# A change to a kernel

A Trainium2 kernel in raw Bass. Each change is traced through the code before it is run; then its result is given, and at the end why.

## The inputs

From the reference program:

~~~python
kernel_name = 'mk_vit_tower_d2_tok_img1024_r4_3e6fa6'
~~~

The reference program's inputs, by name, type and shape:

~~~text
x: float32 [16, 3, 112, 112]
L0_tok_W: float32 [256, 768]
L0_attn_Wq: float32 [256, 256]
L0_attn_Wk: float32 [256, 256]
L0_attn_Wv: float32 [256, 256]
L0_attn_Wb: float32 [256, 4]
L0_attn_conv_q: float32 [4, 256]
L0_attn_conv_k: float32 [4, 256]
L0_attn_conv_v: float32 [4, 256]
L0_attn_g_rms: float32 [64]
L0_attn_Wo: float32 [256, 256]
L0_attn_ln_g: float32 [256]
L0_attn_ln_b: float32 [256]
L0_ffn_wr: float32 [256, 8]
L0_ffn_br: float32 [8]
L0_ffn_w1: float32 [8, 256, 1024]
L0_ffn_b1: float32 [8, 1024]
L0_ffn_w2: float32 [8, 1024, 256]
L0_ffn_b2: float32 [8, 256]
L1_attn_norm_in_w: float32 [256]
L1_attn_conv_w: float32 [256, 1, 4]
L1_attn_conv_b: float32 [256]
L1_attn_q_w: float32 [256, 1024]
L1_attn_k_w: float32 [256, 1024]
L1_attn_v_w: float32 [256, 1024]
L1_attn_out_w: float32 [1024, 256]
L1_attn_alpha_w: float32 [256, 1024]
L1_attn_alpha_b: float32 [1024]
L1_attn_beta_w: float32 [256, 16]
L1_attn_beta_b: float32 [16]
L1_attn_head_norm_w: float32 [16, 64]
L1_attn_u1_w: float32 [256, 64]
L1_attn_u1_b: float32 [64]
L1_attn_u2_w: float32 [64, 256]
L1_attn_u2_b: float32 [256]
L1_attn_ff_norm_w: float32 [256]
L1_attn_ff_w1: float32 [256, 1024]
L1_attn_ff_w3: float32 [256, 1024]
L1_attn_ff_w2: float32 [1024, 256]
L1_ffn_w1: float32 [1024, 256]
L1_ffn_b1: float32 [1024]
L1_ffn_w2: float32 [256, 1024]
L1_ffn_b2: float32 [256]
~~~

## The kernel

This version passes the check below. Parts that the changes do not touch are left out, as marked.

~~~python
import concourse.bass as bass
from concourse import mybir
from contextlib import ExitStack
F32 = mybir.dt.float32
BF16 = mybir.dt.bfloat16
I32 = mybir.dt.int32
E4M3 = mybir.dt.float8e4
E5M10 = mybir.dt.float16
ALU = mybir.AluOpType
ACT = mybir.ActivationFunctionType
AX = mybir.AxisListType
P = 128
B, T, TP = 16, 49, 64
D, KT = 256, 2
BP, HB = B // 2, B // 2
# ... lines 16 to 18 left out
H0, H1, DH = 4, 16, 64
TAPS = 4
# ... lines 21 to 45 left out
def tower(nc, patches, tok_w, qkv0_w, wo0, small_w, moe_w1, moe_w2, moe_b1, moe_b2, rows, params, consts, masks,
          qka_w, v_w, out_w, u2_w, ff_w13, ff_w2, ffn_w1, ffn_w2, out):
    ctx = ExitStack()
    with ctx:
        def sb(name, cols, dt=F32):
            return ctx.enter_context(nc.sbuf_tensor(name, [P, cols], dt))
        def sem(name):
            return ctx.enter_context(nc.semaphore(name))
# ... lines 54 to 60 left out
        X = sb("X", KT * B * TP)[:, :].rearrange("p (k b t) -> p k b t", k=KT, b=B)
        Y = sb("Y", KT * B * TP)[:, :].rearrange("p (k b t) -> p k b t", k=KT, b=B)
        work = sb("work", 4 * B * TP)
        WK = work[:, :].rearrange("p (s b t) -> p s b t", s=4, b=B)
        XC, SQ = WK[:, 0:2], WK[:, 2:4]
        sd = sb("sd", 2 * HN)[:, :].rearrange("p (n b t) -> p n b t", n=2, b=HB)
        ss = sb("ss", B * TP)[:, :].rearrange("p (b t) -> p b t", b=B)
        sys_cols = sb("sys_cols", 2 * 2 * 2 * BL)[:, :].rearrange("p (k c t) -> p k c t", k=2, c=2)
        root = sb("root", 2 * P)
        inv_k, beta_k, beta_kk, q_eps, y_var = [sb(x, P) for x in ("inv_k", "beta_k", "beta_kk", "q_eps", "y_var")]
        beta_tok = sb("beta_tok", P)
# ... lines 72 to 80 left out
        def at(off, n):
            assert off + n <= AR, (off, n)
            return arena[:, off:off + n]
        PS = ctx.enter_context(nc.psum_tensor("PS", [P, 8, 512], F32))
        def bank(i, p=slice(0, P)):
            return PS[p, i, 0:HN].rearrange("p (b t) -> p b t", b=HB)
        def c(name):
            return con[:, CON[name][0]:CON[name][0] + CON[name][1]]
        def mask(name):
            return msk[:, MASK[name][0]:MASK[name][0] + MASK[name][1]]
        def pcol(name, j=0, p=slice(0, P)):
            return par[p, PAR[name][0] + j:PAR[name][0] + j + 1]
        def half(x, n, t0=0):
            if len(x.shape) == 3:
                return x[:, HB * n:HB * n + HB, t0:t0 + T]
            return x[:, :, HB * n:HB * n + HB, t0:t0 + T]
        def over(x, k):
            return x.unsqueeze(1).broadcast_to([x.shape[0], k] + list(x.shape[1:]))
        wb0 = small[:, 0:8].rearrange("p (k n) -> p k n", k=2)
# ... lines 100 to 104 left out
        TW = at(4704, PK * D).rearrange("p (k n) -> p k n", k=PK)
        QW = at(6240, KT * 3 * D).rearrange("p (k n) -> p k n", k=KT)
        TS0 = at(0, BL * (2 * BL + 39))
        WO0 = at(7776, KT * D).rearrange("p (k n) -> p k n", k=KT)
        CV = at(8288, 6 * B * 52).rearrange("p (j b t) -> p j b t", j=6, b=B)
        D0 = at(8288, H0 * BP * DH).rearrange("p (h b v) -> p h b v", h=H0, b=BP)
        OT0 = at(8288 + 2048, KT * B * T).rearrange("p (k b t) -> p k b t", k=KT, b=B)
        KQ = at(13280, 4 * B * TP).rearrange("p (g c b t) -> p g c b t", g=2, c=2, b=B)
        VF = at(17376, 2 * B * TP).rearrange("p (g b t) -> p g b t", g=2, b=B)
# ... lines 114 to 119 stand in the diff
        XS = at(19648, NT * D).rearrange("p (s n) -> p s n", s=NT)
        XT = at(4864, 2 * KT * P).rearrange("p (s k n) -> p s k n", s=2, k=KT)
        G = at(5376, 2 * FT * P).rearrange("p (s f n) -> p s f n", s=2, f=FT)
        YS = at(7424, 2 * D).rearrange("p (s n) -> p s n", s=2)
        YG = at(8288, BP * D).rearrange("p (b n) -> p b n", b=BP)
        NW = 4
        MW = [at(o, 4096) for o in (24608, 28704, 10400, 14496)]
        MW1 = [w[:, 0:2048].rearrange("p (k n) -> p k n", k=KT) for w in MW]
        MW2 = [w[:, 2048:4096].rearrange("p (f n) -> p f n", f=FT) for w in MW]
        MB1 = [at(18592 + 8 * i, 8) for i in range(NW)]
        MB2 = [at(18592 + 8 * NW + D * i, D) for i in range(NW)]
        ZR = at(24608, NT * D)
# ... lines 132 to 139 left out
        TAP1 = at(32868, TAPS * P).rearrange("p (j n) -> p j n", j=TAPS)
# ... lines 141 to 161 left out
        loads = {n: sem("loaded_" + n) for n in (
            "patches0", "patches1", "patches2", "patches3", "patches4", "patches5", "consts", "qkv0", "wo0", "v1", "out_w", "ff13", "ff2", "ffn1", "ffn2")}
        w_loaded = [sem(f"expert_loaded{i}") for i in range(NW)]
        g_loaded = [sem(f"heads_loaded{i}") for i in range(2)]
        out_stored = sem("out_stored")
        zeroed = sem("zeroed")
        fill_ready = sem("fill_ready")
# ... lines 169 to 171 left out
        def table_ahead(func):
            nc.scalar.activation(sd[:, 1, HB - 1, T - 1:T], fill[:, 0:1], func)
        class Norm:
            s = {n: sem("norm_" + n) for n in
# ... lines 176 to 178 left out
            twin_rooted, twin_inverted, twin_spread = [sem("twin_" + x) for x in ("rooted", "inverted", "spread")]
# ... lines 180 to 222 left out
            def act(self, act, wait=None):
                for n in range(2):
                    if wait is not None:
                        wait(act, n)
                    if self.center:
                        act.wait_ge(self.s["centred"], self.vc + n + 1)
                    nc.scalar.activation(half(SQ, n), half(XC if self.center else self.src, n),
                                         ACT.Square).then_inc(self.s["squared"], 1)
                for n in range(2):
                    act.wait_ge(self.s["var_summed"], self.v + n + 1)
                    if self.twin:
                        nc.scalar.activation(self.twin_quarters[n],
                                             PS[:, 2 + n, 0:2 * T].rearrange("p (b t) -> p b t", b=2), ACT.Sqrt,
                                             bias=c("eps11"), scale=1.0 + 1e-6).then_inc(self.twin_rooted, 1)
# ... lines 237 to 239 left out
            def dve_center(self, dve):
                if self.center:
                    for n in range(2):
                        dve.wait_ge(self.s["mean_summed"], self.vc + n + 1)
# ... lines 244 to 252 left out
            def dve(self, dve):
                self.dve_center(dve)
                self.dve_invert(dve)
                for n in range(2):
                    nc.vector.tensor_tensor(half(self.dst, n), half(XC, n), over(self.spread(dve, n), KT),
                                            ALU.mult).then_inc(self.s["done"], 1)
        def conv(dve, dst, src, name, c0, bias, s, base):
            nc.vector.tensor_scalar(dst, src[:, :, 3:52], pcol(name, c0 + 3), bias, ALU.mult,
                                    *(() if bias is None else (ALU.add,))).then_inc(s, 1)
            for i, j in enumerate((2, 1, 0)):
                dve.wait_ge(s, base + i + 1)
                nc.vector.scalar_tensor_tensor(dst, src[:, :, j:j + T], pcol(name, c0 + j), dst,
                                               ALU.mult, ALU.add).then_inc(s, 1)
        class Delta:
# ... lines 267 to 293 left out
            def wait(self, eng, name, value):
                eng.wait_ge(self.s[name], self.before.get(name, 0) + value)
# ... lines 296 to 307 left out
            def n_lengths(self):
                return 5 + (self.root_add is not None)
            def pe_sums(self, pe, bank_):
                for m_ in range(4):
                    m = nc.tensor.transpose(PS[:, bank_, m_ * P:(m_ + 1) * P],
                                            ss[:, 2 * m_:2 * m_ + 2].rearrange("p b t -> p (b t)"), c("ident"))
                m.then_inc(self.s["sums_turned"], 1)
            def pe_cols(self, pe, bank_):
                self.wait(pe, "lengths", self.n_lengths)
                nc.tensor.transpose(PS[0:self.S, bank_, 0:P], beta_kk[:, 0:self.S], c("ident"))
                nc.tensor.transpose(PS[0:self.S, bank_, P:2 * P], beta_k[:, 0:self.S], c("ident")) \
# ... lines 319 to 326 left out
            def dve_lengths(self, dve):
                S = self.S
                r = root[:, 0:2 * S].rearrange("p (k n) -> p k n", k=2)
                self.wait(dve, "rooted", 2)
                steps = [] if self.root_add is None else [
                    lambda: nc.vector.tensor_scalar(r, r, self.root_add, None, ALU.add)]
                steps += [
                    lambda: nc.vector.scalar_tensor_tensor(q_eps[:, 0:S], r[:, 0], self.eps, r[:, 0],
                                                           ALU.mult, ALU.mult),
                    lambda: nc.vector.reciprocal(inv_k[:, 0:S], r[:, 1]),
                    lambda: nc.vector.tensor_tensor(beta_k[:, 0:S], beta_tok[:, 0:S], inv_k[:, 0:S], ALU.mult),
                    lambda: nc.vector.tensor_tensor(beta_kk[:, 0:S], beta_k[:, 0:S], inv_k[:, 0:S], ALU.mult),
                    lambda: nc.vector.tensor_scalar(inv_k[:, 0:S], inv_k[:, 0:S], c("second"), None, ALU.mult)]
                for i, step in enumerate(steps):
                    if i:
                        self.wait(dve, "lengths", i)
                    step().then_inc(self.s["lengths"], 1)
# ... lines 344 to 386 left out
            def pe_out(self, pe, ahead=None):
                S = self.S
                for g, (t0, t1) in enumerate(GROUPS):
                    if ahead is not None:
                        ahead(g)
                    self.wait(pe, "step", 2 * (t1 - 1))
                    if g >= 2:
                        self.wait(pe, "u_kept", 2 * (g - 1))
                    for k in range(2):
                        for r in range(t1 - t0):
                            m = nc.tensor.transpose(PS[:, 2 * (g % 2) + k, r * S:(r + 1) * S],
                                                    self.window(t0 + r, k), c("ident")[0:S, 0:S])
                    m.then_inc(self.s["turned_out"], 1)
            def act_roots(self, act, bank_):
                S = self.S
                self.wait(act, "sums_turned", 1)
                for i in range(2):
                    nc.scalar.activation(
                        root[:, i * S:(i + 1) * S].rearrange("p (h n m) -> p n m h", h=self.nh, n=2),
                        PS[:, bank_, :].rearrange("p (m k n h) -> p k n m h", m=4, k=2, n=2)[:, i, :, :, 0:self.nh],
                        ACT.Sqrt, bias=self.root_bias).then_inc(self.s["rooted"], 1)
# ... lines 408 to 428 left out
            def pe_apply(self, pe, between=None):
# ... lines 430 to 518 left out
            def act_apply(self, act, between=None):
                for i in range(self.nh + 8):
                    if between is not None:
                        between(i)
                    if i < self.nh:
                        self.wait(act, "d1_mm", i + 1)
                        nc.scalar.activation(self.D[:, i], PS[:, i % 2, :].rearrange("p (b v) -> p b v", b=BP),
                                             ACT.Copy).then_inc(self.s["d1_kept"], 1)
                    if 3 <= i < self.nh + 3 and (i - 3) % 2 == 0:
                        self.keep_delta(act, lambda o, i: nc.scalar.activation(o, i, ACT.Copy), i - 3)
                    h = i - 5
                    if 0 <= h < self.nh and h % 2 == 0:
                        self.keep_out(act, lambda o, i: nc.scalar.activation(o, i, ACT.Copy), h)
                    h = i - 6
                    if 0 <= h < self.nh and h % 2:
                        g = h // 2
                        self.kept(act, "out", h - 1)
                        self.kept(act, "out", h)
                        if g >= 3:
                            self.wait(act, "y_step", 2 * (g - 3) + 1)
                        nc.scalar.activation(self.squares(g).rearrange("p (b n) -> p b n", b=BP),
                                             self.W[:, :, g * P:(g + 1) * P], ACT.Square) \
                            .then_inc(self.s["squared"], 1)
                    h = i - 8
                    if 0 <= h < self.nh and h % 2:
                        self.act_root(act, h // 2)
                    if 0 <= i - self.nh - 2 < self.EARLY:
                        self.keep_turned(act, i - self.nh - 2)
                for j in range(self.EARLY, self.nh // 2):
                    self.keep_turned(act, j)
            def keep_turned(self, act, j):
                for q_ in range(2):
                    self.wait(act, "y_turned", 2 * j + q_ + 1)
                    nc.scalar.activation(
                        self.OT[:, j, 8 * q_:8 * q_ + 8, :],
                        PS[:, 2 * (j % 2) + q_, :].rearrange("p (b t) -> p b t", t=TP)[:, :, 0:T],
                        ACT.Copy, scale=self.gain(j)).then_inc(self.s["y_kept"], 1)
            def act_root(self, act, g):
                self.wait(act, "y_step", 2 * g + 2)
                v = y_var[:, g * 2 * BP:(g + 1) * 2 * BP]
                nc.scalar.activation(v, v, ACT.Sqrt).then_inc(self.s["y_rooted"], 1)
            def dve_apply(self, dve):
                for i in range(1, self.nh + 9):
                    h = i - 1
                    if h < self.nh:
# ... lines 564 to 566 left out
                        nc.vector.tensor_tensor(
                            self.ZT[h % 2], PS[:, 2 + h % 2, :].rearrange("p (b v) -> p b v", b=BP),
                            inv_k[:, h * BP:(h + 1) * BP].unsqueeze(2).broadcast_to([P, BP, DH]),
                            ALU.mult).then_inc(self.s["z_kept"], 1)
# ... lines 571 to 576 left out
                    if 0 <= h < self.nh and h % 2:
# ... lines 578 to 580 left out
                        nc.vector.tensor_reduce(v, self.squares(g).rearrange("p (b h v) -> p b h v", b=BP, h=2),
                                                AX.X, ALU.add).then_inc(self.s["y_step"], 1)
# ... lines 583 to 588 left out
            def dve_scale(self, dve, j):
# ... lines 590 to 594 left out
                nc.vector.tensor_tensor(y, y, self.sums(y_var, j).unsqueeze(3).broadcast_to([P, BP, 2, DH]),
                                        ALU.mult).then_inc(self.s["y_done"], 1)
        class WideDelta(Delta):
# ... lines 598 to 613 left out
            def pe_cols(self, pe, bank_):
                self.wait(pe, "lengths", self.n_lengths)
# ... lines 616 to 631 left out
            def dve_cols(self, dve, bank_):
                self.wait(dve, "cols_turned", 1)
                self.cols = sys_cols.rearrange("p k c t -> p (k c t)")[:, 0:2 * BL].rearrange("p (i t) -> p i t", i=2)
                nc.vector.tensor_copy(self.cols, PS[:, bank_, 0:2 * BL].rearrange("p (i t) -> p i t", i=2)) \
                    .then_inc(self.s["lengths"], 1)
            def dve_solve(self, dve):
                self.wait(dve, "lengths", self.n_lengths + 1)
                nj = BL - 1
                for n, t in enumerate((slice(1, self.HALF), slice(self.HALF, BL))):
# ... lines 641 to 643 left out
                    nc.vector.tensor_tensor(
                        self.NSw[:, t, 0:nj],
                        PS[:, n, a:a + rows_ * BL].rearrange("p (t j) -> p t j", j=BL)[:, :, 0:nj],
                        self.cols[:, 0, t].unsqueeze(2).broadcast_to([P, rows_, nj]), ALU.mult) \
                        .then_inc(self.s["rows_in"], 1)
                self.wait(dve, "unit", 1)
                nc.vector.tensor_copy(TS0[:, BL::self.WROW + 1], self.cols[:, 1]).then_inc(self.s["lengths"], 1)
                self.wait(dve, "rows_in", 2)
                self.wait(dve, "lengths", self.n_lengths + 2)
                for i in range(BL - 1):
                    n = BL - 1 - i
                    tmp = work[:, 0:n * (i + 1)].rearrange("p (t j) -> p t j", t=n)
                    if i:
                        self.wait(dve, "step", 2 * i)
                    nc.vector.tensor_tensor(
                        tmp, self.NSw[:, i + 1:BL, i:i + 1].broadcast_to([P, n, i + 1]),
                        self.TSw[:, i:i + 1, BL:BL + i + 1].broadcast_to([P, n, i + 1]), ALU.mult) \
                        .then_inc(self.s["step"], 1)
# ... lines 662 to 670 stand in the diff
                    for r in range(t1 - t0):
                        for cc in range(2):
                            for k in range(2):
                                t = t0 + r
                                if BL * k + t < T:
                                    o, q_, _ = self.block(cc, k)
                                    m = nc.tensor.matmul(PS[q_, 2 * (g % 2) + k, r * S:(r + 1) * S],
                                                         self.TSw[o, t, BL * (1 - k):BL * (1 - k) + TP],
                                                         c("ident")[o, o], start=True, stop=True)
                    m.then_inc(self.s["turned_out"], 1)
# ... lines 681 to 689 stand in the diff
                       lambda j: pcol("g_rms"), WO0)
        wo_kept = sem("wo_kept")
        ln_b = Norm(Y, Y, "eps5")
        aff, res0 = sem("ln_affine"), sem("residual0")
        ln_c = Norm(H, X, "eps5")
        sc_mm, sc_step, ranks_mm, x_turned, x_kept, cleared, scattered = [sem("route_" + x) for x in (
            "scores", "step", "ranks", "turned", "x_kept", "cleared", "scattered")]
        gathered = [sem(f"answers_gathered{i}") for i in range(BP // 2)]
        stored = [sem(f"answers_stored{i}") for i in range(2)]
        xs_loaded = [sem(f"rows_loaded{i}") for i in range(NT)]
        xt_mm, xt_kept, up_mm, gelu, down_mm, y_kept, y_turned, moe_res = [
            sem("moe_" + x) for x in ("rows_turned", "rows_kept", "up", "gelu", "down", "kept",
                                      "turned", "res")]
        ln_d = Norm(H, X, "eps5", twin=True)
        cvw, conv1, silu1 = sem("conv1_in"), sem("conv1"), sem("silu1")
        taps_ready, conv1_mm = sem("taps_ready"), sem("conv1_mm")
        b1_mm, b1_added, b1_kept, v1_mm, v1_kept = sem("beta1_mm"), sem("beta1_added"), sem("beta1_kept"), sem("v1_mm"), sem("v1_kept")
        g_mm, g_copied, g_kept, g_sum, ss_kept = [sem("g_" + x) for x in ("mm", "copied", "kept", "summed", "sums_kept")]
        lv_mm, lv_kept, lv_act, lv_moving, lv_keys, lv_ends = [
            sem("level_" + x) for x in ("mm", "kept", "kept_act", "moving", "keys", "ends")]
        delta1 = Delta(delta0, H1, A1, PT1, W1, U1, D1, OT1, NS1, TS1, 0.0, 1e-6, 1e-6,
                       lambda j: pcol("head_norm", j), OW)
        gate_mm, gate_act = sem("gate_mm"), sem("gate_act")
        ow_kept = sem("ow_kept")
        rms_ff = Norm(X, None, "eps6", center=False)
        rff = sem("rms_ff_out")
        ff_mm, ff_silu, ff_g, ff_down, ff_res = [sem("ff_" + x) for x in ("mm", "silu", "gated", "down", "res")]
# ... lines 717 to 722 stand in the diff
            return x[:, :, 1:T].rearrange("p b (n two i) -> p b n two i", two=2, i=h)
        def later(x, h):
            if h == 32:
                return x[:, :, 17:T].unsqueeze(2)
            if h == 16:
                return x[:, :, 1:T].rearrange("p c (n i) -> p c n i", i=h)[:, :, 0:3:2]
            return x[:, :, 1:T].rearrange("p c (n two i) -> p c n two i", two=2, i=h)[:, :, :, 1]
        def slots_of(h):
# ... lines 731 to 748 left out
        def place_of(part):
            return {gk: i for i, gk in enumerate([gk for gk in order if part(*gk)])}
# ... lines 751 to 776 left out
        def pick(g):
            o = CON["pick"][0] + 30 - 2 * g
            return con[:, o:o + 32]
        def lengths_rows(cc, n):
            return slice(32 * (2 * cc + n), 32 * (2 * cc + n) + 32)
# ... lines 782 to 822 left out
        def keep_answers(dve, j):
# ... lines 824 to 826 left out
            nc.vector.tensor_tensor(YS[:, j % 2], PS[:, 2 + j % 2, 0:D], MB2[j % NW], ALU.add).then_inc(y_kept, 1)
        block = ctx.enter_context(nc.Block())
        @block.sync
        def _(sp):
            for i in range(PK):
                k = slice(i, i + 1)
                sp.dma_start(TW[:, k], tok_w[:, k]).then_inc(loads[f"patches{i}"], 16)
                sp.dma_start(XP[:, k], patches[:, k]).then_inc(loads[f"patches{i}"], 16)
            for dst, src in ((par[:, :], params), (con[:, :], consts), (msk[:, :], masks),
                             (small[:, :], small_w), (u2[:, :], u2_w), (row[:, :], rows)):
                sp.dma_start(dst, src).then_inc(loads["consts"], 16)
            sp.dma_start(QW, qkv0_w).then_inc(loads["qkv0"], 16)
            sp.dma_start(WO0, wo0).then_inc(loads["wo0"], 16)
            sp.wait_ge(zeroed, 1)
            sp.dma_start(by_expert[0:NT * P].rearrange("(j p) n -> p j n", p=P),
                         ZR.rearrange("p (j n) -> p j n", j=NT)).then_inc(cleared, 16)
# ... lines 843 to 845 left out
            sp.wait_ge(cleared, 16)
# ... lines 847 to 870 left out
            sp.dma_start(OW, out_w).then_inc(loads["out_w"], 16)
            sp.wait_ge(g_sum, FT)
            sp.dma_start(VW, v_w).then_inc(loads["v1"], 16)
            delta1.wait(sp, "out_mm", H1)
            sp.dma_start(FW13, ff_w13).then_inc(loads["ff13"], 16)
            sp.dma_start(FW2, ff_w2).then_inc(loads["ff2"], 16)
            sp.dma_start(LW1, ffn_w1).then_inc(loads["ffn1"], 16)
            sp.dma_start(LW2, ffn_w2).then_inc(loads["ffn2"], 16)
            for v in range(4):
                k, n = v // 2, v % 2
                sp.wait_ge(fin, v + 1)
                sp.dma_start(out[k * P:(k + 1) * P].rearrange("d b t -> d (b t)")[:, n * HN:(n + 1) * HN],
                             RES[:, k, HB * n:HB * n + HB].rearrange("p b t -> p (b t)")).then_inc(out_stored, 16)
            sp.wait_ge(out_stored, 64)
        @block.gpsimd
        def _(pool):
            nc.gpsimd.memset(ZR, 0.0).then_inc(zeroed, 1)
            for x in (CV, KQ, VF):
# ... lines 889 to 897 stand in the diff
                nc.gpsimd.tensor_tensor(TAP1[:, j], c("ident"), pcol("conv_w", TAPS + j).broadcast_to([P, P]),
                                        ALU.mult).then_inc(taps_ready, 1)
            pool.wait_ge(sc_step, N_ROUTE)
            pool.wait_ge(cleared, 16)
            for b in range(BP):
                pool.wait_ge(x_kept, b + 1)
                pool.indirect_dma_start(by_expert, bass.IndirectOffsetOnAxis(scatter_row[:, b:b + 1], 0),
# ... lines 905 to 912 left out
            nc.gpsimd.memset(at(0, H1 * BP * 2 * T), 0.0).then_inc(zeroed, 1)
            def older_keys(g, k):
# ... lines 915 to 923 left out
                if h == 32:
                    nc.gpsimd.tensor_tensor(K[:, :, 0:1], K[:, :, 0:1], ends[:, :, 16:17], ALU.mult).then_inc(lv_keys, 1)
# ... lines 926 to 931 left out
                else:
                    end = end.broadcast_to([P, B, n, q])
                nc.gpsimd.tensor_tensor(older, older, end, ALU.mult).then_inc(lv_keys, 1)
                pool.wait_ge(lv_keys, keys_of[g, k] + 1)
                e0, e1 = eb[:, :, :, 0, q - 1], eb[:, :, :, 1, q - 1]
                nc.gpsimd.tensor_tensor(e1, e1, e0, ALU.mult).then_inc(lv_ends, 1)
# ... lines 938 to 947 left out
            delta1.pool_apply(pool)
        @block.scalar
        def _(act):
            act.wait_ge(fill_ready, 2)
            table_ahead(ACT.Sqrt)
            act.wait_ge(loads["consts"], 96)
            for i, u in enumerate((0, 2, 1, 3)):
# ... lines 955 to 981 stand in the diff
            for b in range(BP):
                act.wait_ge(x_turned, b + 1)
                nc.scalar.activation(XTOK[:, b], PS[:, b % 4, 0:D], ACT.Copy).then_inc(x_kept, 1)
            for j in range(NT):
                act.wait_ge(w_loaded[j % NW], 64 * (j // NW + 1))
                if j >= 2:
                    act.wait_ge(down_mm, j - 1)
# ... lines 989 to 993 left out
            table_ahead(ACT.Sqrt)
            ln_d.act(act)
            for n in range(2):
                act.wait_ge(conv1_mm, n + 1)
                nc.scalar.activation(half(Y[:, 1], n), bank(4 + 3 * n), ACT.Silu, bias=pcol("conv_b", 1)).then_inc(silu1, 1)
                act.wait_ge(conv1, TAPS * (n + 1))
                nc.scalar.activation(half(Y[:, 0], n), half(Y[:, 0], n), ACT.Silu).then_inc(silu1, 1)
            act.wait_ge(Norm.s["done"], ln_d.vc + 2)
            def keep_value(u):
                b, n = u // 2, u % 2
                act.wait_ge(v1_mm, u + 1)
                nc.scalar.activation(W1[:, b, n * 512:(n + 1) * 512], PS[:, value_bank(u), :], ACT.Copy).then_inc(v1_kept, 1)
            def keep_piece(g, u):
                cc, n = u // 2, u % 2
                dst = (KQ_SET[g % NSET][:, 1], K_SET[g % NSET], DECAY_SET[g % NSET])[cc]
                src = bank(piece[g, u] % 3)
# ... lines 1010 to 1015 left out
                if cc < 2:
                    nc.scalar.activation(half(dst, n), src, ACT.Copy).then_inc(g_copied, 1)
                    nc.scalar.activation(half(WK[:, 2 * (g % 2) + cc], n), src, ACT.Square).then_inc(g_kept, 1)
                else:
                    nc.scalar.activation(half(dst, n), src, ACT.Sigmoid, bias=pcol("alpha_b", g)).then_inc(g_kept, 1)
# ... lines 1021 to 1039 left out
            for tau in range(N_STEPS):
# ... lines 1041 to 1049 left out
                if tau == TURNED:
                    act.wait_ge(b1_added, 1)
                    nc.scalar.activation(beta_tok[:, :], beta_tok[:, :], ACT.Sigmoid).then_inc(b1_kept, 1)
                    delta1.act_roots(act, 3)
                if tau == TURNED + 1:
                    for n in range(2):
                        act.wait_ge(gate_mm, n + 1)
                        nc.scalar.activation(sd[0:DH, n], bank(1 + n, slice(0, DH)), ACT.Silu,
                                             bias=pcol("u1_b", 0, slice(0, DH))).then_inc(gate_act, 1)
                if 0 <= tau - TURNED - 1 < V_TAIL:
                    keep_value(tau - TURNED - 1)
            def keep_gate(u):
                act.wait_ge(gate_mm, 3 + u)
                nc.scalar.activation(half(Y[:, u // 2], u % 2), bank(4 + u), ACT.Sigmoid,
                                     bias=pcol("u2_b", u // 2)).then_inc(gate_act, 1)
# ... lines 1065 to 1088 left out
            table_ahead(ACT.Sqrt)
            ln_e.act(act)
            for f in range(FT):
# ... lines 1092 to 1094 left out
                nc.scalar.activation(HQ[:, f % 4].rearrange("p (n x) -> p n x", n=2),
                                     PS[:, 4 + 2 * (f % 2):6 + 2 * (f % 2), 0:HN], ACT.Relu,
                                     bias=pcol("ffn_b1", f), saturate=False).then_inc(l_quant, 1)
            act.wait_ge(bq_step, 2)
            for v in range(4):
                k, n = v // 2, v % 2
                act.wait_ge(l_down, FT + v)
                nc.scalar.activation(YQ[:, k, HB * n:HB * n + HB], bank(v), ACT.Identity,
                                     bias=pcol("ffn_b2", k)).then_inc(l_kept, 1)
        @block.tensor
        def _(pe):
            pe.wait_ge(fill_ready, 2)
            spin(16, 7)
            for k in range(PK):
                pe.wait_ge(loads[f"patches{k}"], 32)
                for u in (0, 2, 1, 3):
                    m = nc.tensor.matmul(PS[:, u, 0:HN], TW[:, k, (u // 2) * P:(u // 2 + 1) * P],
                                         XP[:, k, (u % 2) * HN:(u % 2) * HN + HN], start=(k == 0), stop=(k == PK - 1))
                    if k == PK - 1:
                        m.then_inc(tok_mm, 1)
# ... lines 1115 to 1157 stand in the diff
                    r = slice(DH * hd, DH * hd + DH)
                    for b in range(8):
                        bb = 8 * q_ + b
                        m = nc.tensor.matmul(
                            PS[TP * (b % 2):TP * (b % 2) + TP, 2 * (u % 2) + hd,
# ... lines 1163 to 1175 stand in the diff
            ln_c.pe(pe, wait_half(res0, 1, 2), 7, 16)
            pe.wait_ge(Norm.s["done"], ln_c.vc + 2)
            for b in range(BP):
                for k in range(KT):
                    m = nc.tensor.matmul(PS[:, 4, b * E:(b + 1) * E],
                                         X[:, k, 2 * b:2 * b + 2].rearrange("p b t -> p (b t)"), wr[:, k],
                                         start=(k == 0), stop=(k == KT - 1))
            m.then_inc(sc_mm, 1)
            for b in range(BP):
                if b >= 4:
                    pe.wait_ge(x_kept, b - 3)
                for k in range(KT):
                    m = nc.tensor.transpose(PS[:, b % 4, k * P:(k + 1) * P],
                                            X[:, k, 2 * b:2 * b + 2].rearrange("p b t -> p (b t)"), c("ident"))
                m.then_inc(x_turned, 1)
            pe.wait_ge(sc_step, 7)
            for i, name in enumerate(("upto_rows", "ones")):
# ... lines 1193 to 1196 left out
            def turn(j):
# ... lines 1198 to 1200 left out
                for k in range(KT):
                    m = nc.tensor.transpose(PS[:, j % 2, k * P:(k + 1) * P], XS[:, j, k * P:(k + 1) * P], c("ident"))
# ... lines 1203 to 1239 left out
                    m = nc.tensor.transpose(PS[:, 4 + b % 4, k * P:(k + 1) * P], YG[:, b, k * P:(k + 1) * P], c("ident"))
                m.then_inc(y_turned, 1)
            ln_d.pe(pe, wait_half(moe_res, BP // 2, BP), 0, 0)
            pe.wait_ge(taps_ready, TAPS)
# ... lines 1244 to 1259 left out
            def lengths(g):
# ... lines 1261 to 1306 left out
            for tau in range(N_STEPS):
# ... lines 1308 to 1324 left out
                if tau == TURNED:
                    pe.wait_ge(Norm.s["done"], ln_d.vc + 2)
# ... lines 1327 to 1336 left out
                if 0 <= tau - TURNED - 1 < V_TAIL:
                    pe.wait_ge(loads["v1"], 16)
# ... lines 1339 to 1346 left out
            for g in range(delta1.NGI):
                if g == 3:
                    delta1.wait(pe, "lengths", delta1.n_lengths + 1)
# ... lines 1350 to 1355 left out
            def ahead(g):
                o = V_TAIL + sum(V_AHEAD[:g])
                for u in range(o, o + V_AHEAD[g]):
                    value(u)
                if g == 5:
                    pe.wait_ge(v1_kept, 2 * BP)
                    pe.wait_ge(gate_act, 2)
                    gate(0)
                    gate(1)
                if g == 6:
                    gate(2)
# ... lines 1367 to 1371 left out
            pe.wait_ge(loads["out_w"], 16)
            delta1.pe_apply(pe, gate_between)
            rms_ff.pe(pe, None, 0, 28)
            pe.wait_ge(loads["ff13"], 16)
# ... lines 1376 to 1393 left out
            pe.wait_ge(loads["ff2"], 16)
# ... lines 1395 to 1400 left out
            pe.wait_ge(loads["ffn1"], 16)
            pe.wait_ge(wq_kept, 1)
            pe.wait_ge(Norm.s["done"], ln_e.vc + 2)
            def l_up(f):
                if f >= 2:
                    pe.wait_ge(l_quant, f - 1)
                for n in range(2):
                    for k in range(KT):
                        m = nc.tensor.matmul(bank(4 + 2 * (f % 2) + n), LW1[:, k, f * P:(f + 1) * P],
                                             half(X[:, k], n), start=(k == 0), stop=(k == KT - 1))
# ... lines 1411 to 1421 left out
                    l_up(f)
                if f >= 2:
                    l_dn(f - 2)
        @block.vector
        def _(dve):
            nc.vector.memset(PS[:, :, HN:512], 0.0).then_inc(fill_ready, 1)
            nc.vector.memset(fill, 0.0).then_inc(fill_ready, 1)
# ... lines 1429 to 1445 stand in the diff
                for cc, (dst, name) in enumerate(((A0, "strict"), (PT0, "upto"))):
# ... lines 1447 to 1452 stand in the diff
            delta0.dve_apply(dve)
            for i, u in enumerate((0, 2, 1, 3)):
                delta0.wait(dve, "proj_mm", i + 1)
                nc.vector.tensor_tensor(half(Y[:, u // 2], u % 2), bank(4 + u), half(X[:, u // 2], u % 2), ALU.add) \
                    .then_inc(wo_kept, 1)
            ln_b.dve(dve)
            for n in range(2):
                for k in range(KT):
                    y = half(Y[:, k], n)
                    dve.wait_ge(Norm.s["done"], ln_b.vc + n + 1)
                    nc.vector.tensor_scalar(y, y, pcol("ln_g", k), pcol("ln_b", k), ALU.mult, ALU.add).then_inc(aff, 1)
                dve.wait_ge(aff, 2 * (n + 1))
                nc.vector.tensor_tensor(half(H, n), half(H, n), half(Y, n), ALU.add).then_inc(res0, 1)
            ln_c.dve(dve)
            dve.wait_ge(sc_mm, 1)
            for i, step in enumerate(route):
# ... lines 1469 to 1473 left out
            for j in range(NT):
# ... lines 1475 to 1477 left out
                nc.vector.tensor_copy(XT[:, j % 2].rearrange("p k n -> p (k n)"), PS[:, j % 2, 0:D]).then_inc(xt_kept, 1)
# ... lines 1479 to 1482 left out
            for b in range(BP):
                dve.wait_ge(y_turned, b + 1)
                h = H[:, :, 2 * b:2 * b + 2, 0:T]
                nc.vector.tensor_tensor(
                    h, h, PS[:, 4 + b % 4, 0:D].rearrange("p (k c t) -> p k c t", k=KT, c=2)[:, :, :, 0:T],
                    ALU.add).then_inc(moe_res, 1)
            nc.vector.memset(XP1[:, :, :, 0:3], 0.0).then_inc(cvw, 1)
            ln_d.dve_center(dve)
            for n in range(2):
                dve.wait_ge(Norm.twin_rooted, n + 1)
                nc.vector.reciprocal(ln_d.twin_quarters[n], ln_d.twin_quarters[n]).then_inc(Norm.twin_inverted, 1)
            ln_d.dve_invert(dve)
            def conv1_in(n, k):
                dve.wait_ge(Norm.twin_spread, n + 1)
                nc.vector.scalar_tensor_tensor(XP1[:, k, HB * n:HB * n + HB, 3:52], half(XC[:, k], n),
                                               pcol("norm_in", k), bank(n), ALU.mult, ALU.mult).then_inc(cvw, 1)
# ... lines 1499 to 1507 left out
            for n in range(2):
                nc.vector.tensor_tensor(half(X, n), half(XC, n), over(ln_d.spread(dve, n), KT),
                                        ALU.mult).then_inc(Norm.s["done"], 1)
            dve.wait_ge(zeroed, 10)
# ... lines 1512 to 1530 left out
            def later_moving(g, k):
# ... lines 1532 to 1537 left out
                if h == 32:
                    v = moving[:, :, :, 33:T]
                    nc.vector.tensor_tensor(v, v, over(ends[:, :, 32:33].broadcast_to([P, B, 16]), 2),
                                            ALU.mult).then_inc(lv_moving, 1)
                elif h == 2:
                    v = moving[:, :, :, 2:T:2]
                    nc.vector.tensor_tensor(v, v, over(ends[:, :, 1:T:2], 2), ALU.mult).then_inc(lv_moving, 1)
# ... lines 1545 to 1550 left out
            for tau in range(N_STEPS):
# ... lines 1552 to 1562 left out
                if tau == TURNED - 1:
                    dve.wait_ge(g_sum, FT)
                    nc.vector.tensor_copy(ss[:, 0:HB, 0:T], bank(3)).then_inc(ss_kept, 1)
                if tau == TURNED:
                    dve.wait_ge(b1_mm, 1)
                    nc.vector.tensor_tensor(beta_tok[:, :].rearrange("p (h b) -> p h b", h=H1),
                                            PS[:, 0, 0:P].rearrange("p (b h) -> p h b", h=H1),
                                            bb_rows.unsqueeze(2).broadcast_to([P, H1, BP]), ALU.add).then_inc(b1_added, 1)
# ... lines 1571 to 1577 left out
            for i, u in enumerate((0, 2, 1, 3)):
                k, n = u // 2, u % 2
                delta1.wait(dve, "proj_mm", i + 1)
                nc.vector.tensor_tensor(half(Y[:, k], n), half(Y[:, k], n), bank(4 + u), ALU.mult).then_inc(ow_kept, 1)
# ... lines 1582 to 1585 left out
            for n in range(2):
                scale = rms_ff.spread(dve, n)
                for k in range(KT):
                    nc.vector.scalar_tensor_tensor(half(SQ[:, k], n), half(X[:, k], n), pcol("ff_norm", k),
                                                   scale, ALU.mult, ALU.mult).then_inc(rff, 1)
# ... lines 1591 to 1657 left out
def kernel(**inputs):
# ... lines 1659 to 1665 left out
    conv = lambda w: w.T.reshape(KT, P, TAPS).transpose(1, 0, 2).reshape(P, KT * TAPS)
# ... lines 1667 to 1679 left out
    consts, masks = _constants(np)
# ... lines 1681 to 1685 left out
        "wo0": _tiles(np, a["L0_attn_Wo"], KT), "small_w": small,
# ... lines 1687 to 1707 left out
~~~

## The check

Each version is built for the chip and then run in the instruction-level simulator with its race detector on. The run must end, and the outputs must be finite and agree with the reference within bounds. A version can fail by a data race, a semaphore race, a deadlock, NaN or inf, wrong values, a read of memory that it has not written, or a refusal by the build. The simulator fills memory that was never written with NaN and refuses most reads of bytes that still belong to an earlier tile.

## Change 1, to the kernel above

~~~diff
--- before.py
+++ after.py
@@ -114,6 +114,8 @@
         NS0 = at(28704, BL * BL)
         U0 = at(31300, H0 * BP * T).rearrange("p (h b t) -> p h b t", h=H0, b=BP)
         W0 = at(19424, BP * D).rearrange("p (b n) -> p b n", b=BP)
+        TAP0 = at(29400, TAPS * P).rearrange("p (j n) -> p j n", j=TAPS)
+        WB0 = at(29400 + TAPS * P, KT * 32).rearrange("p (k n) -> p k n", k=KT)
         A0 = at(21472, H0 * BP * T).rearrange("p (h b t) -> p h b t", h=H0, b=BP)
         PT0 = at(23040, H0 * BP * T).rearrange("p (h b t) -> p h b t", h=H0, b=BP)
         XTOK = at(0, BP * D).rearrange("p (b n) -> p b n", b=BP)
@@ -662,9 +664,10 @@
                     self.wait(dve, "step", 2 * i + 1)
                     rows_ = self.TSw[:, i + 1:BL, BL:BL + i + 1]
                     nc.vector.tensor_tensor(rows_, rows_, tmp, ALU.subtract).then_inc(self.s["step"], 1)
-            def pe_out(self, pe):
+            def pe_out(self, pe, ahead):
                 S = self.S
                 for g, (t0, t1) in enumerate(GROUPS):
+                    ahead(g)
                     self.wait(pe, "step", 2 * (t1 - 1))
                     if g >= 2:
                         self.wait(pe, "u_kept", 2 * (g - 1))
@@ -681,9 +684,10 @@
         tok_mm, tok_kept = sem("tok_mm"), sem("tok_kept")
         ln_a = Norm(H, X, "eps5")
         proj0, proj0_kept = sem("proj0"), sem("proj0_kept")
-        beta0_mm, beta0_kept = sem("beta0_mm"), sem("beta0_kept")
+        beta0_kept = sem("beta0_kept")
         conv0, silu0 = sem("conv0"), sem("silu0")
         qk_sq, qk_sum, qk_done = [sem("qk0_" + x) for x in ("squared", "summed", "kept")]
+        taps0_ready, conv0_mm = sem("taps0_ready"), sem("conv0_mm")
         v0_turned, v0_kept = sem("v0_turned"), sem("v0_kept")
         pairs0_mm, pairs0_kept = sem("pairs0_mm"), sem("pairs0_kept")
         delta0 = WideDelta(None, H0, A0, PT0, W0, U0, D0, OT0, None, None, c("eps6"), None, 1e-5,
@@ -717,6 +721,12 @@
         ln_e = Norm(H, X, "eps5")
         wq_kept, bq_step, l_mm, l_quant, l_down, l_kept, fin = [
             sem("ffn_" + x) for x in ("wq", "bq", "mm", "quantized", "down", "kept", "fin")]
+        heads0 = (0, 2, 1, 3, 4, 5)
+        convolved0 = [KQ[:, 0, 1], KQ[:, 1, 1], KQ[:, 0, 0], KQ[:, 1, 0], VF[:, 0], VF[:, 1]]
+        def tap0(j, i):
+            return pcol(("convq", "convk", "convv")[j // 2], TAPS * (j % 2) + i)
+        def proj0_bank(u):
+            return 4 + u % 4 if u < 10 else (4, 7)[u - 10]
         def wait_half(s, *values):
             return lambda eng, n: eng.wait_ge(s, values[n])
         def blocks(x, h):
@@ -889,9 +899,14 @@
                 nc.gpsimd.memset(x, 0.0).then_inc(zeroed, 1)
             for x in (X, Y, ss, A0, PT0):
                 nc.gpsimd.memset(x, 0.0).then_inc(zeroed, 1)
-            pool.wait_ge(proj0, 12)
-            pool.wait_ge(cleared, 16)
-            pool.wait_ge(qk_sum, 1)
+            pool.wait_ge(loads["consts"], 96)
+            nc.gpsimd.memset(WB0, 0.0).then_inc(taps0_ready, 1)
+            for j in range(TAPS):
+                nc.gpsimd.tensor_tensor(TAP0[:, j], c("ident"), tap0(5, j).broadcast_to([P, P]),
+                                        ALU.mult).then_inc(taps0_ready, 1)
+            pool.wait_ge(taps0_ready, 1)
+            nc.gpsimd.tensor_copy(WB0[:, :, H0:2 * H0], wb0).then_inc(taps0_ready, 1)
+            pool.wait_ge(tok_mm, 4)
             delta0.pool_clear(pool)
             delta0.pool_apply(pool)
             for j in range(TAPS):
@@ -955,27 +970,59 @@
                 act.wait_ge(tok_mm, i + 1)
                 nc.scalar.activation(half(H[:, u // 2], u % 2), bank(u), ACT.Copy).then_inc(tok_kept, 1)
             ln_a.act(act)
-            act.wait_ge(zeroed, 2)
-            for u in range(12):
+            table_ahead(ACT.Silu)
+            act.wait_ge(zeroed, 4)
+            def keep_head0(u):
+                j, b = heads0[u // 2], slice(HB * (u % 2), HB * (u % 2) + HB)
                 act.wait_ge(proj0, u + 1)
-                nc.scalar.activation(CV[:, u // 2, HB * (u % 2):HB * (u % 2) + HB, 3:52], bank(4 + u % 4),
-                                     ACT.Copy).then_inc(proj0_kept, 1)
-            act.wait_ge(beta0_mm, 1)
-            nc.scalar.activation(beta_tok[:, 0:H0 * BP].rearrange("p (h b) -> p h b", h=H0),
-                                 PS[:, 0, 0:H0 * BP].rearrange("p (b h) -> p h b", h=H0), ACT.Sigmoid) \
+                m = nc.scalar.activation(CV[:, j, b, 3:52], bank(proj0_bank(u)), ACT.Copy)
+                if u < 10:
+                    m = nc.scalar.activation(convolved0[j][:, b, 0:T], bank(proj0_bank(u)), ACT.Copy, scale=tap0(j, 3))
+                m.then_inc(proj0_kept, 1)
+            def silu_head0(i):
+                x = convolved0[heads0[i]][:, :, 0:T]
+                act.wait_ge(conv0, 3 * (i + 1))
+                nc.scalar.activation(x, x, ACT.Silu).then_inc(silu0, 1)
+            def square_head0(i):
+                act.wait_ge(silu0, i + 1)
+                nc.scalar.activation(WK[:, heads0[i], :, 0:T], convolved0[heads0[i]][:, :, 0:T], ACT.Square).then_inc(qk_sq, 1)
+            def keep_v0(k):
+                for q_ in range(2):
+                    act.wait_ge(v0_turned, 2 * k + q_ + 1)
+                    nc.scalar.activation(W0[:, 4 * q_:4 * q_ + 4, k * P:(k + 1) * P],
+                                         PS[:, (4, 7)[q_], :].rearrange("p (b n) -> p b n", b=4), ACT.Copy).then_inc(v0_kept, 1)
+            for u in range(6):
+                keep_head0(u)
+            silu_head0(0)
+            keep_head0(6)
+            square_head0(0)
+            keep_head0(7)
+            silu_head0(1)
+            square_head0(1)
+            keep_head0(8)
+            keep_head0(9)
+            for i in (2, 3):
+                silu_head0(i)
+                square_head0(i)
+            silu_head0(4)
+            delta0.act_roots(act, 6)
+            nc.scalar.activation(
+                beta_tok[:, 0:H0 * BP].rearrange("p (h n m) -> p n m h", h=H0, n=2),
+                PS[:, 6, :].rearrange("p (m k n h) -> p k n m h", m=4, k=2, n=2)[:, 0, :, :, H0:2 * H0], ACT.Sigmoid) \
                 .then_inc(beta0_kept, 1)
-            dst0 = [KQ[:, 0, 1], KQ[:, 1, 1], KQ[:, 0, 0], KQ[:, 1, 0], VF[:, 0], VF[:, 1]]
-            for j in range(6):
-                act.wait_ge(conv0, 4 * (j + 1))
-                x = dst0[j][:, :, 0:T]
-                nc.scalar.activation(x, x, ACT.Silu).then_inc(silu0, 1)
-                if j < 4:
-                    act.wait_ge(silu0, j + 1)
-                    nc.scalar.activation(WK[:, j, :, 0:T], x, ACT.Square).then_inc(qk_sq, 1)
-            delta0.act_roots(act, 4)
+            keep_v0(0)
             delta0.act_mask(act)
+            keep_head0(10)
+            keep_head0(11)
+            for n in range(2):
+                act.wait_ge(conv0_mm, n + 1)
+                nc.scalar.activation(VF[:, 1, HB * n:HB * n + HB, 0:T], bank(5 + n), ACT.Silu).then_inc(silu0, 1)
+            table_ahead(ACT.Sqrt)
             for g in range(delta0.NGO):
+                if g == 4:
+                    keep_v0(1)
                 delta0.act_out(act, g)
+            delta0.act_apply(act)
             delta0.act_apply(act)
             ln_b.act(act)
             ln_c.act(act)
@@ -1115,43 +1162,19 @@
             pe.wait_ge(loads["consts"], 96)
             ln_a.pe(pe, wait_half(tok_kept, 2, 4), 7, 0)
             pe.wait_ge(loads["qkv0"], 16)
-            for u in range(12):
-                j, n = u // 2, u % 2
-                pe.wait_ge(Norm.s["done"], ln_a.vc + n + 1)
+            def project0(u):
+                j, n = heads0[u // 2], u % 2
+                if u < 2:
+                    pe.wait_ge(Norm.s["done"], ln_a.vc + n + 1)
                 if u >= 4:
-                    pe.wait_ge(proj0_kept, u - 3)
+                    pe.wait_ge(proj0_kept, min(u - 3, 6))
                 for k in range(KT):
-                    m = nc.tensor.matmul(bank(4 + u % 4), QW[:, k, j * P:(j + 1) * P], half(X[:, k], n),
+                    m = nc.tensor.matmul(bank(proj0_bank(u)), QW[:, k, j * P:(j + 1) * P], half(X[:, k], n),
                                          start=(k == 0), stop=(k == KT - 1))
                 m.then_inc(proj0, 1)
-            pe.wait_ge(zeroed, 9)
-            for b in range(BP):
-                for k in range(KT):
-                    m = nc.tensor.matmul(PS[:, 0, b * H0:(b + 1) * H0],
-                                         X[:, k, 2 * b:2 * b + 2].rearrange("p b t -> p (b t)"), wb0[:, k],
-                                         start=(k == 0), stop=(k == KT - 1))
-            m.then_inc(beta0_mm, 1)
-            pe.wait_ge(proj0_kept, 12)
-            pe.wait_ge(qk_sq, 4)
-            for g in range(2):
-                for cc in range(2):
-                    for n in range(2):
-                        m = nc.tensor.matmul(bank(4, lengths_rows(cc, n)), pick(g), half(WK[:, 2 * cc + g], n),
-                                             start=(g == 0), stop=(g == 1))
-            m.then_inc(qk_sum, 1)
-            pe.wait_ge(silu0, 6)
-            pe.wait_ge(beta0_kept, 1)
-            for b in range(BP):
-                if b >= 4:
-                    pe.wait_ge(v0_kept, b - 3)
-                for k in range(KT):
-                    m = nc.tensor.transpose(PS[:, b % 4, k * P:(k + 1) * P],
-                                            VF[:, k, 2 * b:2 * b + 2].rearrange("p b t -> p (b t)"), c("ident"))
-                m.then_inc(v0_turned, 1)
-            pe.wait_ge(qk_done, 1)
-            pe.wait_ge(v0_kept, 8)
-            for u in range(4):
+            def pairs0(u):
                 g, q_ = u // 2, u % 2
+                pe.wait_ge(silu0, 2 * (g + 1))
                 if u >= 2:
                     pe.wait_ge(pairs0_kept, 2 * (u - 1))
                 for hd in range(2):
@@ -1163,13 +1186,61 @@
                                (b // 2) * 2 * T:(b // 2 + 1) * 2 * T],
                             KQ[r, g, 0, bb, :], KQ[r, g, :, bb, 0:T], start=True, stop=True)
                 m.then_inc(pairs0_mm, 1)
+            def turn_v0(k):
+                for q_ in range(2):
+                    for b in range(4):
+                        m = nc.tensor.transpose(PS[:, (4, 7)[q_], b * P:(b + 1) * P],
+                                                VF[:, k, 8 * q_ + 2 * b:8 * q_ + 2 * b + 2].rearrange("p b t -> p (b t)"),
+                                                c("ident"))
+                    m.then_inc(v0_turned, 1)
+            for u in range(10):
+                project0(u)
+            pe.wait_ge(zeroed, 9)
+            for u in range(2):
+                pairs0(u)
+            pe.wait_ge(taps0_ready, 2 + TAPS)
+            pe.wait_ge(proj0_kept, 8)
+            for k in range(KT):
+                for n in range(2):
+                    nc.tensor.matmul(bank(6, lengths_rows(0, n)), WB0[:, k], half(X[:, k], n), start=(k == 0), stop=False)
+            pe.wait_ge(qk_sq, 4)
+            for g in range(2):
+                for cc in range(2):
+                    for n in range(2):
+                        m = nc.tensor.matmul(bank(6, lengths_rows(cc, n)), pick(g), half(WK[:, 2 * cc + g], n),
+                                             start=(cc == 1 and g == 0), stop=(g == 1))
+            m.then_inc(qk_sum, 1)
+            pairs0(2)
+            pe.wait_ge(qk_done, 1)
+            delta0.pe_sums(pe, 6)
+            pairs0(3)
+            pe.wait_ge(silu0, 5)
+            pe.wait_ge(proj0_kept, 10)
+            turn_v0(0)
             pe.wait_ge(pairs0_kept, 8)
-            delta0.pe_sums(pe, 4)
             for n in range(2):
                 delta0.pe_rows(pe, n)
             delta0.pe_cols(pe, 5)
+            pe.wait_ge(v0_kept, 2)
+            for u in (10, 11):
+                project0(u)
+            delta0.wait(pe, "lengths", delta0.n_lengths + 1)
+            pe.wait_ge(beta0_kept, 1)
+            for n in range(2):
+                pe.wait_ge(proj0_kept, 11 + n)
+                for j in range(TAPS):
+                    m = nc.tensor.matmul(bank(5 + n), TAP0[:, j], CV[:, 5, HB * n:HB * n + HB, j:j + T],
+                                         start=(j == 0), stop=(j == TAPS - 1))
+                m.then_inc(conv0_mm, 1)
             delta0.wait(pe, "rows_in", 2)
-            delta0.pe_out(pe)
+            def ahead0(g):
+                if g == 4:
+                    pe.wait_ge(silu0, 7)
+                    turn_v0(1)
+            delta0.pe_out(pe, ahead0)
+            pe.wait_ge(v0_kept, 4)
+            pe.wait_ge(loads["wo0"], 16)
+            delta0.pe_apply(pe)
             pe.wait_ge(loads["wo0"], 16)
             delta0.pe_apply(pe)
             ln_b.pe(pe, wait_half(wo_kept, 2, 4), 0, 4)
@@ -1429,17 +1500,15 @@
             dve.wait_ge(loads["consts"], 96)
             dve.wait_ge(zeroed, 9)
             ln_a.dve(dve)
-            taps = ("convq", "convk", "convv")
-            dst0 = [KQ[:, 0, 1], KQ[:, 1, 1], KQ[:, 0, 0], KQ[:, 1, 0], VF[:, 0], VF[:, 1]]
-            for j in range(6):
-                dve.wait_ge(proj0_kept, 2 * (j + 1))
-                conv(dve, dst0[j][:, :, 0:T], CV[:, j], taps[j // 2], TAPS * (j % 2), None, conv0, 4 * j)
-            dve.wait_ge(qk_sum, 1)
-            nc.vector.tensor_copy(ss[:, 0:HB, 0:T], bank(4)).then_inc(qk_done, 1)
-            for b in range(BP):
-                dve.wait_ge(v0_turned, b + 1)
-                nc.vector.tensor_copy(W0[:, b], PS[:, b % 4, 0:D]).then_inc(v0_kept, 1)
-            for u in range(4):
+            def conv_head0(i):
+                j = heads0[i]
+                x = convolved0[j][:, :, 0:T]
+                dve.wait_ge(proj0_kept, 2 * (i + 1))
+                for n, t in enumerate((2, 1, 0)):
+                    if n:
+                        dve.wait_ge(conv0, 3 * i + n)
+                    nc.vector.scalar_tensor_tensor(x, CV[:, j, :, t:t + T], tap0(j, t), x, ALU.mult, ALU.add).then_inc(conv0, 1)
+            def keep_pairs0(u):
                 g, q_ = u // 2, u % 2
                 dve.wait_ge(pairs0_mm, u + 1)
                 src = PS[:, 2 * (u % 2):2 * (u % 2) + 2, 0:8 * T].rearrange("p h (b c t) -> p h b c t", b=4, c=2)
@@ -1447,6 +1516,17 @@
                     m = mask(name).unsqueeze(1).unsqueeze(1).broadcast_to([P, 2, 4, T])
                     nc.vector.copy_predicated(dst[:, 2 * g:2 * g + 2, 4 * q_:4 * q_ + 4, :], m, src[:, :, :, cc]) \
                         .then_inc(pairs0_kept, 1)
+            for i in range(4):
+                conv_head0(i)
+            for u in range(2):
+                keep_pairs0(u)
+            conv_head0(4)
+            dve.wait_ge(qk_sum, 1)
+            nc.vector.tensor_copy(ss[:, 0:HB, 0:T], bank(6)).then_inc(qk_done, 1)
+            for u in range(2, 4):
+                keep_pairs0(u)
+            dve.wait_ge(beta0_kept, 1)
+            delta0.dve_lengths(dve)
             delta0.dve_lengths(dve)
             delta0.dve_cols(dve, 5)
             delta0.dve_solve(dve)
~~~

### Trace

1. Hunks in order.
 - Arena: adds `TAP0` at 29400..29912 and `WB0` at 29912..29976.
 - `WideDelta.pe_out` takes `ahead` and calls it once per group.
 - Semaphores: `beta0_mm` goes; `taps0_ready` and `conv0_mm` come.
 - Helpers: `heads0`, `convolved0`, `tap0`, `proj0_bank` (banks 4..7, then 4 and 7).
 - Pool: waits on `proj0`, `cleared` and `qk_sum` go; builds of `TAP0` and `WB0` come, then `tok_mm` 4.
 - Scalar: new order of head keeps, silus, squares, roots, beta sigmoid, v keeps; one more `delta0.act_apply(act)`.
 - Tensor: `project0`, `pairs0`, `turn_v0`, beta merged in bank 6, tap matmuls in banks 5 and 6; one more `delta0.pe_apply(pe)`.
 - Vector: three-tap convs, pairs, copy of bank 6, one more `delta0.dve_lengths(dve)`.

2. Arena overlap. `NS0` begins at 28704 with BL*BL columns. BL's definition is left out; `TS0` rows are 2*BL+39 wide and the read `BL*(1-k)+TP` needs BL+64 of them, so BL is at least 25. At 25, `NS0` ends at 29329, below 29400. `U0` begins at 31300, above 29976. `ZR` reaches 24608+NT*256 and NT is left out, so its edge stays open.

3. Pool build. `WB0` is memset (taps0_ready 1), four TAP0 products bring it to 5, `pool.wait_ge(taps0_ready, 1)` follows, and the copy of `wb0` brings it to 6. The tensor queue waits for `2 + TAPS` = 6. The memset is certainly complete once `taps0_ready` is at 1 in Pool's order of instructions, and each core works on its own partitions for both. `TS0` lies under `XP`'s region at 0, and `tok_mm` 4 covers the last read of it.

4. Projection banks. Trip u=0 uses bank 4; u=4 reuses bank 4 after `proj0_kept` 1; u=9 uses bank 5 after `min(6, 6)` = 6, and u=5's keep of bank 5 is the sixth. Keep u=0..9 issues two activations, the second carrying the increment; the queue is FIFO. u=10 goes to bank 4 and u=11 to bank 7 after `v0_kept` 2, which covers both transposes of `turn_v0(0)`. Those transposes in 4 and 7 wait for `proj0_kept` 10. These closes hold.

5. Convs. Head 0: `proj0_kept` 2, increments 1..3, silu waits 3. The fifth waits 10, ends at 15, and `silu_head0(4)` waits 15. Head five uses `conv0_mm` 1 and 2 and two silu increments, 6 and 7; `ahead0(4)` waits 7. Counts agree.

6. Bank 6. Beta lands there after `proj0_kept` 8, which covers u=2 and u=6 of that bank. Within rows cc=0 the first matmul has `start=(k == 0)`, then the picks have start False for cc=0. Columns of halves n sit in separate quadrants, so clearing bits does not cross. `pe_sums` overwrites bank 6 after `qk_done` 1, which is the copy's completion. The later tap matmul in bank 6 waits for `beta0_kept` 1, behind the root reads in the scalar queue.

7. Does the vector queue still run the lengths once? Hunk header `-1447,6 +1516,17` gives eleven added lines, and the eleventh is `+            delta0.dve_lengths(dve)` before the unchanged one. So it runs twice. Take `root_add` None, as `delta0` passes it (the twelfth argument); then n_lengths is 5 for the base property (a WideDelta override may stand in left-out lines). The first call makes five increments: 1..5.

8. The second call, by hand. Step 0 waits `rooted` 2, already met, and writes `q_eps`. Step 1 waits `lengths` 1, already met, and rewrites `inv_k` with the reciprocal, while the first call's last step, `inv_k` times `c("second")`, has no wait behind it. Step 2 waits `lengths` 2, met long ago, and reads the `inv_k` just written by step 1. The VectorE page of the Trainium skill says that a same-engine read after write is not safe without the semaphore; here the wait no longer covers this writer. Step 3 has the same hole for `beta_k`.

9. Other engines. `pe_cols` waits `lengths` n_lengths = 5, met by the first call, then (in the base form shown; the wide body is left out) transposes `beta_kk` and `beta_k`. The second call writes those two tiles with no order against the tensor queue's reads. The tensor wait for n_lengths + 1 = 6 is met by the second call's first step, not by the `dve_cols` copy out of bank 5. The tap matmul then writes bank 5 while `dve_cols` may still read it: another unordered pair, and a bank collision.

10. Are the other doubled calls real? Header `-1163,13 +1186,61` counts with both `pe_apply` lines, so tensor runs it twice; scalar runs `act_apply` twice; vector runs `dve_apply` once. On the second pass waits such as `self.wait(act, "d1_mm", i + 1)` are met already, so nothing hangs on the lines shown, but PSUM banks are rewritten under the vector queue's reads, `y_var` is rooted again, and `delta1`'s `before` offsets are too small. The queues progress instead of stopping, so a hang is not met first.

11. Weighing. Every wait inside the repeated lengths is stale on every schedule, and it comes earliest in the program: reads of `inv_k` and `beta_k` after unsynchronised vector writes, then `pe_cols` against `beta_kk` and `beta_k`. Wrong values and mis-met semaphores (step 9, step 10) would follow later. The forecast is a data race reported by the detector at the second `dve_lengths`.

Verdict before the run: it fails with a data race (chance of passing: 3 in 100).

### Result

The version failed with a data race.

~~~text
RaceCondition: Single-core race (core 0)
WRITE(inv_k) without proper synchronization with prior op WRITE(inv_k) which is DVE instruction #37, but this WRITE is only synchronized with DVE instructions through #36.
Prior Instruction I-7865 : DVE TensorScalarPtr wait:S[delta_lengths]>=4 out=[dt.float32@inv_k_set:[[128, 128], [1, 32]]] in=[dt.float32@inv_k_set:[[128, 128], [1, 32]], dt.float32@con_set+587:[[617, 128], [1, 1]]] op0=AluOpType.mult reverse0=False op1=AluOpType.bypass reverse1=False apply_transpose=False is_tensor_scalar_addr=False is_scalar_tensor_tensor=False is_tensor_tensor_scan=False negate_second_output=False  update:S[delta_lengths]++1
Current Instruction I-7869 : DVE Reciprocal wait:S[delta_lengths]>=1 out=[dt.float32@inv_k_set:[[128, 128], [1, 32]]] in=[dt.float32@root_set+32:[[256, 128], [1, 32]]]  update:S[delta_lengths]++1
~~~

## Trying a fix

Steps 7, 8 and 10 found it. I-7865 (delta_lengths>=4, DVE #37) is the first call's scaling of inv_k; I-7869 (delta_lengths>=1) is the second call's reciprocal, synchronized only through #36. Each doubled call, dve_lengths, act_apply and pe_apply, must run once.

~~~diff
--- before.py
+++ after.py
@@ -1024,5 +1024,4 @@
                 delta0.act_out(act, g)
             delta0.act_apply(act)
-            delta0.act_apply(act)
             ln_b.act(act)
             ln_c.act(act)
@@ -1240,6 +1239,4 @@
             delta0.pe_out(pe, ahead0)
             pe.wait_ge(v0_kept, 4)
-            pe.wait_ge(loads["wo0"], 16)
-            delta0.pe_apply(pe)
             pe.wait_ge(loads["wo0"], 16)
             delta0.pe_apply(pe)
@@ -1528,5 +1525,4 @@
             dve.wait_ge(beta0_kept, 1)
             delta0.dve_lengths(dve)
-            delta0.dve_lengths(dve)
             delta0.dve_cols(dve, 5)
             delta0.dve_solve(dve)
~~~

With one call each, every step of dve_lengths waits for its own predecessor, n_lengths + 1 again means the dve_cols copy, and the apply counts match between the queues. The patch adds no wait and no space. What remains open is whether ZR reaches TAP0 at 29400, now that Pool no longer waits for cleared, and what the left-out body of pool_clear touches. The printed counts and bank handovers agree, so a pass is likely. Chance of passing: 88 in 100.

The patched version passed the check.

The pass confirms that with single calls the race on `inv_k` is gone and that the new schedule holds in the simulator; the patched version was not run on a chip. The patch cures the fault and gives up nothing of the change. The hunks for `act_apply` and `pe_apply` were not tested alone. "every step of dve_lengths waits for its own predecessor" holds from the second step on: the first waits for `rooted` 2. The forecast's doubt over `ZR` and `pool_clear` rests on left-out lines.

## Why change 1 failed

A wait for a count orders only the increments that must come before that count; once passed, it orders nothing new. Before the change, with a single call, each step after the first waited for the count that the step before it makes; in the second call that count is already there.

A chip is likely harmed (not run). The VectorE page calls a same-engine read after write unsafe without a semaphore, as the second `beta_k` product would be. By the PSUM page the early write of bank 5 is a collision if it overlaps the copy in `dve_cols`.

The trace in hindsight. Steps 7 and 8 decided it: five increments, then a reciprocal whose wait is already met. Step 11 is false where it puts first "reads of `inv_k` and `beta_k` after unsynchronised vector writes": the first report is a write after a write of `inv_k`. Step 3's "`TS0` lies under `XP`'s region" rested on a left-out line. In steps 7 and 9 the wide `n_lengths` and `pe_cols` were partly unseen; the printed wait for 4 fits five steps. The second faults of steps 9 and 10 are absent from the patched version; how they would end was not run. Its pass supports steps 2 to 6 in the simulator, though not step 2's open edge of `ZR` by arithmetic. Step 2 also passes over `MW`: its second buffer, 28704 to 32800, covers `TAP0` and `WB0`, and the loads that fill it stand in left-out lines.

To carry over. When a diff leaves a helper called twice in a row, compare each absolute wait in the second call with the waits that the first has passed and the count it leaves: waits already passed order nothing new, and later thresholds of other engines are met early.
